# A change to a kernel

A Trainium2 kernel in Tile for eight cores. Each change is traced through the code before it is run; then its result is given, and at the end why.

## The inputs

From the reference program:

~~~python
kernel_name = 'mk_xattn_ffn_d1_seqx_r2_7ed6f2'
~~~

The reference program's inputs, by name, type and shape, before any split over the cores:

~~~text
x: bfloat16 [16, 224, 512]
ctx_1024: bfloat16 [16, 750, 512]
L0_xattn_Wq: bfloat16 [512, 512]
L0_xattn_Wk: bfloat16 [512, 512]
L0_xattn_Wv: bfloat16 [512, 512]
L0_xattn_Wo: bfloat16 [512, 512]
L0_ffn_W_sw: bfloat16 [512, 8]
L0_ffn_b_sw: bfloat16 [8]
L0_ffn_W1: bfloat16 [8, 512, 2048]
L0_ffn_b1: bfloat16 [8, 2048]
L0_ffn_W2: bfloat16 [8, 2048, 512]
L0_ffn_b2: bfloat16 [8, 512]
~~~

## The kernel

This version passes the check below.

~~~python
import contextlib
import concourse.bass as bass
from concourse import mybir
from concourse.replica_groups import get_cc_xor_peer_info
BF = mybir.dt.bfloat16
F32 = mybir.dt.float32
I32 = mybir.dt.int32
U32 = mybir.dt.uint32
ACT = mybir.ActivationFunctionType
ALU = mybir.AluOpType
ENG = mybir.EngineType
R8 = ("core_a", "core_b", "hbm")
D = 512
NB = 2
L = 224
ST = 6
SK = 125
TT = 4
TP = 112
NT = 32
FF = 2048
E = 8
LEAD = 10
CR = 1504
CN = (128, 128, 128, 64)
UN = (128, 192, 128)
NQ = 7
GROUPS = [list(range(8))]
def input_shard_spec():
    return {
        "x": (R8, None, None),
        "ctx_1024": (R8, None, None),
        "L0_ffn_W1": (R8, None, None),
        "L0_ffn_b1": (R8, None),
        "L0_ffn_W2": (R8, None, None),
        "L0_ffn_b2": (R8, None),
    }
def kernel(tc, ins, outs):
    nc = tc.nc
    out = outs[0].rearrange("b l d -> (b l) d")
    x = ins["x"].rearrange("b l d -> (b l) d")
    ctx = ins["ctx_1024"].rearrange("b s d -> (b s) d")
    wd = {n: ins["L0_xattn_W" + n] for n in "kqvo"}
    wsw = ins["L0_ffn_W_sw"]
    bsw = ins["L0_ffn_b_sw"]
    w1 = ins["L0_ffn_W1"].rearrange("e d f -> (e d) f")
    b1 = ins["L0_ffn_b1"].rearrange("e f -> (e f)")
    w2 = ins["L0_ffn_W2"].rearrange("e f d -> (e f) d")
    b2 = ins["L0_ffn_b2"]
    xr = nc.dram_tensor("xr", [E, TT, TP, D], BF)
    with (
        tc.sbuf_pool(name="const", bufs=1) as cp,
        tc.sbuf_pool(name="work", bufs=3) as wp,
        tc.psum_pool(name="ps_big", bufs=3) as pb,
        tc.psum_pool(name="ps_small", bufs=2) as psm,
    ):
        rcnt = cp.tile([2 * E, E], BF, name="rcnt")
        ridx = cp.tile([128, E, 12], F32, name="ridx")
        idx_all = cp.tile([128, E, 4], I32, name="idx_all")
        y0_all = cp.tile([TP, E, 2, D], BF, name="y0_all")
        rows_all = [cp.tile([128, E // 2, D], BF, name="rows_all%d" % q) for q in range(NQ)]
        with tc.manual_schedule(engines={ENG.PE, ENG.Activation, ENG.DVE, ENG.Pool}):
            body = _body(tc, nc, cp, wp, pb, psm, out, x, ctx, wd, wsw, bsw, w1, b1, w2, b2, xr, rcnt, ridx, idx_all, y0_all, rows_all)
            next(body)
            with tc.collective(
                replica_groups=GROUPS,
                shared_outs=[xr[:, :, :, :], rcnt[:], ridx[:], idx_all[:], y0_all[:]] + [r[:] for r in rows_all],
                sems=7 + NQ,
            ) as cc:
                with contextlib.suppress(StopIteration):
                    body.send(cc)
class Plan:
    SCORES, SIGMOID, LAG = 0.36, 1.6, 0.2
    def __init__(self):
        self.items, self.ready = [], {}
        self.pe = self.dve = self.act = 0.0
        self.banks = [0.0, 0.0]
        self.big = [0.0, 0.0, 0.0]
        self.group = 0
    def done(self, **ready):
        self.pe = self.dve = self.act = max(ready.values())
        self.ready.update(ready)
    def add(self, f, pe, dve, deps, rank, name):
        self.items.append((f, pe, dve, deps, rank, name))
    def start(self, item):
        f, pe, dve, deps, rank, name = item
        if any(d not in self.ready for d in deps):
            return None
        at = max([self.ready[d] + x for d, x in deps.items()], default=0.0)
        return max(at, self.banks[-2]) if pe else at
    def score_start(self):
        g = self.group
        if g == 24 or (g >= LEAD and "a%d" % ((g - LEAD) // 3) not in self.ready):
            return None
        b, m, tp = g // 12, (g % 12) // 3, g % 3
        deps = ["k%d%d0" % (b, m), "q%d%d" % (b, m)] + (["k%d%d1" % (b, m)] if tp else [])
        if any(d not in self.ready for d in deps):
            return None
        return max([self.ready[d] for d in deps] + self.big[-3:-1])
    def run(self, scores):
        while self.items or self.group < 24:
            s = self.score_start()
            best = None
            for item in self.items:
                at = self.start(item)
                if at is None:
                    continue
                rank = item[4] if item[1] else -1
                if isinstance(rank, tuple):
                    ahead = rank[1] - self.group // 3
                    rank = 0 if ahead <= 1 else 2 if ahead == 2 else 4
                key = (max(0.0, at - self.pe - 0.05), rank)
                if best is None or key < best[0]:
                    best = (key, item, at)
            if s is not None and (best is None or s <= self.pe + 0.05 or s - self.pe < best[0][0]):
                scores(self.group)
                self.pe = max(self.pe, s) + self.SCORES
                for _ in range(2):
                    self.act = max(self.act, self.pe + self.LAG) + self.SIGMOID / 2
                    self.big.append(self.act + 0.1)
                self.ready["s%d" % self.group] = self.act + 0.1
                self.group += 1
                continue
            assert best is not None
            f, pe, dve, deps, rank, name = best[1]
            f()
            self.items.remove(best[1])
            end = max(best[2], self.pe) + pe if pe else best[2]
            if pe:
                self.pe = end
            if dve:
                self.dve = max(self.dve, end + (self.LAG if pe else 0.0)) + dve
                end = self.dve + 0.1
            self.ready[name] = end
            if pe:
                self.banks.append(end)
def _body(tc, nc, cp, wp, pb, psm, out, x, ctx, wd, wsw, bsw, w1, b1, w2, b2, xr, rcnt, ridx, idx_all, y0_all, rows_all):
    V, S, P, G = nc.vector, nc.scalar, nc.tensor, nc.gpsimd
    pid = nc.vector.partition_id()
    pid_sp = nc.sync.partition_id()
    def to_rank0(dst, src, sem, acquire):
        for arm in tc.SwitchCoreId([ENG.Pool]):
            rank = arm.logical % 8
            masks = {r: get_cc_xor_peer_info(arm.logical - rank + r, r, node_id_4=arm.node_id_4) for r in range(8)}
            to = masks[rank]
            cc.remote_dma(dst(rank), src, remote_sem=sem, pid=to.peer_pid, routing_id=to.peer_routing_id, dma_engine_mask=to.peer_dma_mask)
            if rank == 0:
                cc.wait_inc(sem, sum(m.peer_dma_mask.bit_count() for m in masks.values()), acquire=acquire)
    early_cm = tc.sbuf_pool(name="early", bufs=1)
    ep = early_cm.__enter__()
    wT = {n: cp.tile([128, 4, D], BF, name="wT_" + n) for n in "kqvo"}
    ctxT_ = ep.tile([128, 4, CR], BF, name="ctxT")
    ctxT = ctxT_[:, :, :NB * ST * SK].rearrange("p i (b t s) -> p i b t s", b=NB, t=ST)
    ctx_end = ep.tile([128, 4, 16], BF, name="ctx_end")
    def load_wT(n, m0, m1):
        nc.sync.dma_start_transpose(out=wT[n][:, :, m0 * 128:m1 * 128], in_=wd[n][m0 * 128:m1 * 128, :])
    def load_ctxT(r0, r1):
        nc.sync.dma_start_transpose(out=ctxT_[:, :, r0:r1], in_=ctx[r0:r1, :])
    x_sb = cp.tile([TP, TT, D], BF, name="x_sb")
    x_v = x.rearrange("(j p) d -> p j d", p=TP)
    w_sb = {n: ep.tile([128, D], BF, name="w_sb_" + n) for n in "kq"}
    nc.sync.dma_start(out=x_sb[:, 0:2], in_=x_v[:, 0:2])
    nc.scalar.dma_start(out=w_sb["k"][:], in_=wd["k"][:128, :])
    nc.scalar.dma_start(out=w_sb["q"][:], in_=wd["q"][:128, :])
    nc.scalar.dma_start(out=x_sb[:, 2:4], in_=x_v[:, 2:4])
    load_ctxT(0, 384)
    load_ctxT(384, 752)
    load_wT("v", 0, 4)
    load_wT("k", 1, 4)
    load_wT("q", 1, 4)
    load_ctxT(752, 1488)
    nc.sync.dma_start_transpose(out=ctx_end[:], in_=ctx[NB * ST * SK - 16:, :])
    load_wT("o", 0, 4)
    wsw_sb = cp.tile([128, 4, E], BF, name="wsw_sb")
    nc.sync.dma_start(out=wsw_sb[:], in_=wsw.rearrange("(k p) e -> p k e", p=128))
    bsw_sb = cp.tile([TP, E], BF, name="bsw_sb")
    nc.sync.dma_start(out=bsw_sb[:], in_=bsw[:].partition_broadcast(TP))
    b1_sb = cp.tile([16, 128], BF, name="b1_sb")
    nc.sync.dma_start(out=b1_sb[:], in_=b1.rearrange("(t p) -> t p", p=128))
    b2_sb = cp.tile([128, D], BF, name="b2_sb")
    nc.sync.dma_start(out=b2_sb[:], in_=b2[0, :].partition_broadcast(128))
    w1_sb = cp.tile([128, 4, FF], BF, name="w1_sb")
    nc.sync.dma_start(out=w1_sb[:], in_=w1.rearrange("(k p) f -> p k f", p=128))
    w2_sb = cp.tile([128, 16, D], BF, name="w2_sb")
    nc.sync.dma_start(out=w2_sb[:], in_=w2.rearrange("(k p) d -> p k d", p=128))
    ident = cp.tile([128, 128], BF, name="ident")
    ones = cp.tile([128, 128], BF, name="ones")
    G.memset(ones[:], 1.0)
    G.affine_select(out=ident[:], in_=ones[:], pattern=[[1, 128]], compare_op=ALU.is_equal, fill=0.0, base=0, channel_multiplier=-1)
    mhalf = cp.tile([128, 1], F32, name="mhalf")
    G.memset(mhalf[:], -0.5)
    tri = cp.tile([128, 128], BF, name="tri")
    G.affine_select(out=tri[:], in_=ones[:], pattern=[[1, 128]], compare_op=ALU.is_ge, fill=0.0, base=0, channel_multiplier=-1)
    warm = cp.tile([1, 1], F32, name="warm")
    S.activation(out=warm[:], in_=mhalf[:1], func=ACT.Sigmoid)
    def late_consts():
        c = {}
        c["iota_e"] = cp.tile([TP, E], U32, name="iota_e")
        G.iota(c["iota_e"][:], pattern=[[1, E]], base=0, channel_multiplier=0)
        c["iota_s"] = cp.tile([TP, 448], BF, name="iota_s")
        G.iota(c["iota_s"][:], pattern=[[1, 448]], base=-224, channel_multiplier=0, allow_small_or_imprecise_dtypes=True)
        c["zero"] = cp.tile([128, 4 * 6 * E], BF, name="zero")
        G.memset(c["zero"][:], 0.0)
        c["row_p"] = cp.tile([TP, 1], F32, name="row_p")
        G.iota(c["row_p"][:], pattern=[[0, 1]], base=0, channel_multiplier=1, allow_small_or_imprecise_dtypes=True)
        tab = cp.tile([TP, NT], F32, name="tab")
        G.iota(tab[:], pattern=[[TP, NT]], base=TP, channel_multiplier=0, allow_small_or_imprecise_dtypes=True)
        c["row_t"] = cp.tile([TP, TT], F32, name="row_t")
        c["tab"] = tab
        low = cp.tile([2 * E, E], BF, name="low")
        G.memset(low[:], 1.0)
        G.affine_select(out=low[:], in_=low[:], pattern=[[2, E]], compare_op=ALU.is_ge, fill=0.0, base=-1, channel_multiplier=-1)
        c["lower"] = cp.tile([2 * E, TP], BF, name="lower")
        c["low"] = low
        c["pick"] = cp.tile([TP, 2, 2], BF, name="pick")
        G.memset(c["pick"][:], 0.0)
        for h in range(2):
            G.memset(c["pick"][:, h, h:h + 1], 1.0)
        for g in xg:
            G.memset(g[:], 0)
        for q in range(NQ):
            G.memset(rows_all[q][:].rearrange("p r d -> p (r d)").bitcast(F32), 0.0)
        return c
    xg = [cp.tile([128, D], BF, name="xg%d" % u) for u in range(4)]
    xnT = cp.tile([128, 4, TT, TP], BF, name="xnT")
    kT = ep.tile([128, 4, NB, ST, SK], BF, name="kT")
    v_sb = ep.tile([SK, NB, ST, D], BF, name="v_sb")
    qT = cp.tile([128, 4, NB, L], BF, name="qT")
    oT = cp.tile([128, 4, NB, L], BF, name="oT")
    def copy_v(o, i):
        V.tensor_copy(out=o, in_=i)
    def copy_s(o, i):
        S.copy(out=o, in_=i)
    def copy_g(o, i):
        G.tensor_copy(out=o, in_=i)
    def small(shape, dt, name):
        return psm.tile(shape, dt, name=name, tag="small")
    def big(shape, dt, name):
        return pb.tile(shape, dt, name=name, tag="big")
    def ln_stats(src, n, nm):
        st = wp.tile([128, 6], F32, name="st_" + nm, tag="st", bufs=4)
        V.bn_stats(out=st[:n], in_=src)
        mv = wp.tile([128, 2], F32, name="mv_" + nm, tag="mv", bufs=4)
        V.bn_aggr(out=mv[:n], in_=st[:n])
        ve = wp.tile([128, 1], F32, name="ve_" + nm, tag="ve", bufs=4)
        V.tensor_scalar(out=ve[:n], in0=mv[:n, 1:2], scalar1=1e-5, scalar2=None, op0=ALU.add)
        rs = wp.tile([128, 1], F32, name="rs_" + nm, tag="rs", bufs=4)
        G.tensor_tensor(out=rs[:n], in0=ve[:n], in1=mhalf[:n], op=ALU.pow)
        return mv, ve, rs
    def transpose_rows(dst, src, n, alloc=small, cp_=copy_v):
        ps = alloc([128, 4, 128], BF, "ps_r")
        for i in range(4):
            P.transpose(ps[:, i, :n], src[:, i * 128:(i + 1) * 128], ident[:n, :n])
        cp_(dst, ps[:, :, :n])
    xln = {}
    def x_stats(j):
        xln[j] = ln_stats(x_sb[:, j], TP, "x")
    def x_norm(j):
        mv, _, rs = xln.pop(j)
        xn = wp.tile([TP, D], BF, name="xn", tag="row", bufs=3)
        V.tensor_scalar(out=xn[:], in0=x_sb[:, j], scalar1=mv[:TP, 0:1], scalar2=rs[:TP], op0=ALU.subtract, op1=ALU.mult)
        xln[j] = xn
    def x_t(j, alloc=small, cp_=copy_v):
        transpose_rows(xnT[:, :, j, :], xln.pop(j), TP, alloc, cp_)
    def proj_k(b, m, hf, alloc=small, cp_=copy_v):
        ps = alloc([128, 3 * SK], F32, "ps_k")
        for i in range(4):
            P.matmul(ps[:], lhsT=wT["k"][:, i, m * 128:(m + 1) * 128], rhs=ctxT[:, i, b, hf * 3:hf * 3 + 3, :], start=(i == 0), stop=(i == 3))
        cp_(kT[:, m, b, hf * 3:hf * 3 + 3, :], ps[:])
    def proj_v(b, t, alloc=small):
        ps = alloc([SK, D], F32, "ps_v")
        for i in range(4):
            P.matmul(ps[:], lhsT=ctxT[:, i, b, t, :], rhs=wT["v"][:, i, :], start=(i == 0), stop=(i == 3))
        copy_v(v_sb[:, b, t, :], ps[:])
    def proj_q(m, b, alloc=small, cp_=copy_v):
        ps = alloc([128, L], F32, "ps_q")
        for i in range(4):
            P.matmul(ps[:], lhsT=wT["q"][:, i, m * 128:(m + 1) * 128], rhs=xnT[:, i, 2 * b:2 * b + 2, :], start=(i == 0), stop=(i == 3))
        cp_(qT[:, m, b], ps[:])
    pts = {}
    def scores(g):
        b, m, tp = g // 12, (g % 12) // 3, g % 3
        scs = [big([SK, 2, 512], F32, "sc") for _ in range(2)]
        for t2 in range(2):
            for hh in range(4):
                P.matmul(
                    scs[hh // 2][:, hh % 2, t2 * L:(t2 + 1) * L],
                    lhsT=kT[hh * 32:(hh + 1) * 32, m, b, tp * 2 + t2, :],
                    rhs=qT[hh * 32:(hh + 1) * 32, m, b, :],
                    start=True, stop=True,
                )
        pts[g] = []
        for hp in range(2):
            pt = wp.tile([SK, 2, 2, L], BF, name="pt", bufs=2 * LEAD)
            S.activation(out=pt[:].rearrange("p a b l -> p a (b l)"), in_=scs[hp][:, :, :2 * L], func=ACT.Sigmoid, scale=32.0 ** -0.5)
            pts[g].append(pt)
    o_ps = {}
    def av(g, alloc=small):
        b, m, tp = g // 12, (g % 12) // 3, g % 3
        if tp == 0:
            o_ps[0] = alloc([128, L], F32, "o_ps")
        for t2 in range(2):
            t = tp * 2 + t2
            for hh in range(4):
                P.matmul(
                    o_ps[0][hh * 32:(hh + 1) * 32, :],
                    lhsT=v_sb[:, b, t, m * 128 + hh * 32:m * 128 + (hh + 1) * 32],
                    rhs=pts[g][hh // 2][:, hh % 2, t2, :],
                    start=(t == 0), stop=(t == ST - 1),
                )
        del pts[g]
        if tp == 2:
            copy_v(oT[:, m, b, :], o_ps[0][:])
    x1f = cp.tile([TP, 2, D], F32, name="x1f")
    x1b = cp.tile([TP, TT, D], BF, name="x1b")
    norm_sc = cp.tile([TP, TT, 2], F32, name="norm_sc")
    onehot = cp.tile([TP, TT, E], BF, name="onehot")
    y0 = cp.tile([TP, 2, D], BF, name="y0")
    csum = cp.tile([TP, E], F32, name="csum")
    K = {}
    def router_consts():
        ps = small([TP, E], F32, "ps_c")
        for i in range(4):
            P.matmul(ps[:], lhsT=ones[:, :TP], rhs=wsw_sb[:, i, :], start=(i == 0), stop=(i == 3))
        copy_v(csum[:], ps[:])
    class Half:
        def __init__(self, b):
            self.b = b
            self.x1b = [x1b[:, 2 * b + lh] for lh in range(2)]
            self.x1T = [wp.tile([128, 4, TP], BF, name="x1T", bufs=2) for _ in range(2)]
            self.mv = cp.tile([TP, 2, 2], F32, name="mv%d" % b)
            self.st = cp.tile([TP, 2, 6], F32, name="st%d" % b)
            self.x1 = [None, None]
        def wo(self, lh, ps, m0, m1):
            if m0 == 0:
                P.matmul(ps, lhsT=ident[:TP, :TP], rhs=x_sb[:, 2 * self.b + lh], start=True, stop=False)
            for m in range(m0, m1):
                P.matmul(ps, lhsT=oT[:, m, self.b, lh * TP:(lh + 1) * TP], rhs=wT["o"][:, m, :], start=False, stop=(m == 3))
        def stats(self, lh, src):
            V.bn_stats(out=self.st[:, lh], in_=src)
        def scales_a(self):
            b, mv = self.b, self.mv
            for lh in range(2):
                V.bn_aggr(out=mv[:, lh], in_=self.st[:, lh])
            self.ve = cp.tile([TP, 2], F32, name="ve%d" % b)
            V.tensor_scalar(out=self.ve[:], in0=mv[:, :, 1], scalar1=1e-5, scalar2=None, op0=ALU.add)
            self.rs = cp.tile([TP, 2], F32, name="rs%d" % b)
            G.tensor_tensor(out=self.rs[:], in0=self.ve[:], in1=mhalf[:TP, 0:1].to_broadcast([TP, 2]), op=ALU.pow)
        def scales_b(self):
            b, mv = self.b, self.mv
            t0 = cp.tile([TP, 2, E], F32, name="t0%d" % b)
            V.tensor_tensor(out=t0[:], in0=csum[:].unsqueeze(1).to_broadcast([TP, 2, E]), in1=mv[:, :, 0:1].to_broadcast([TP, 2, E]), op=ALU.mult)
            std = cp.tile([TP, 2], F32, name="std%d" % b)
            V.tensor_tensor(out=std[:], in0=self.ve[:], in1=self.rs[:], op=ALU.mult)
            t1 = cp.tile([TP, 2, E], F32, name="t1%d" % b)
            V.tensor_tensor(out=t1[:], in0=bsw_sb[:].unsqueeze(1).to_broadcast([TP, 2, E]), in1=std[:].unsqueeze(2).to_broadcast([TP, 2, E]), op=ALU.mult)
            self.off = cp.tile([TP, 2, E], F32, name="off%d" % b)
            V.tensor_tensor(out=self.off[:], in0=t0[:], in1=t1[:], op=ALU.subtract)
        def scales_c(self):
            b, mv = self.b, self.mv
            sc = norm_sc[:, 2 * b:2 * b + 2]
            V.tensor_copy(out=sc[:, :, 0], in_=self.rs[:])
            V.scalar_tensor_tensor(out=sc[:, :, 1], in0=mv[:, :, 0], scalar=-1.0, in1=self.rs[:], op0=ALU.mult, op1=ALU.mult)
            self.rs1 = cp.tile([TP, 2], F32, name="rs1%d" % b)
            V.tensor_scalar(out=self.rs1[:], in0=self.rs[:], scalar1=1.0, scalar2=None, op0=ALU.add)
        def base(self, lh, src, on_act):
            scale, offset = self.rs1[:, lh:lh + 1], norm_sc[:, 2 * self.b + lh, 1:2]
            if on_act:
                S.activation(out=y0[:, lh], in_=src, func=ACT.Identity, bias=offset, scale=scale)
            else:
                G.tensor_scalar(out=y0[:, lh], in0=src, scalar1=scale, scalar2=offset, op0=ALU.mult, op1=ALU.add)
        def transposes(self, lh, alloc, cp_):
            transpose_rows(self.x1T[lh][:], self.x1b[lh], TP, alloc, cp_)
        def logits(self, alloc=small):
            lps = alloc([TP, 2, E], F32, "lps")
            for lh in range(2):
                for i in range(4):
                    P.matmul(lps[:, lh], lhsT=self.x1T[lh][:, i, :], rhs=wsw_sb[:, i, :], start=(i == 0), stop=(i == 3))
            lg = cp.tile([TP, 2, E], F32, name="lg%d" % self.b)
            V.tensor_tensor(out=lg[:], in0=lps[:], in1=self.off[:], op=ALU.subtract)
            mx = cp.tile([TP, 2, 8], F32, name="mx%d" % self.b)
            ix = cp.tile([TP, 2, 8], U32, name="ix%d" % self.b)
            for lh in range(2):
                V.max(out=mx[:, lh], in_=lg[:, lh])
            for lh in range(2):
                V.max_index(out=ix[:, lh], in_max=mx[:, lh], in_values=lg[:, lh])
            V.tensor_tensor(out=onehot[:, 2 * self.b:2 * self.b + 2], in0=K["iota_e"][:].unsqueeze(1).to_broadcast([TP, 2, E]), in1=ix[:, :, 0:1].to_broadcast([TP, 2, E]), op=ALU.is_equal)
        def send(self, lh):
            j = 2 * self.b + lh
            cc.remote_dma_broadcast_einops(xr[:, j], x1b[:, j], remote_sem=cc.sems[self.b], repeat="R p d -> S R p d")
        def send_both(self):
            j = 2 * self.b
            cc.remote_dma_broadcast_einops(xr[:, j:j + 2], x1b[:, j:j + 2], remote_sem=cc.sems[self.b], repeat="R p j d -> S R j p d")
    b1T = cp.tile([128, 16], F32, name="b1T")
    def bias_column():
        b1ps = small([128, 16], BF, "b1ps")
        P.transpose(b1ps[:], b1_sb[:], ident[:16, :16])
        copy_v(b1T[:], b1ps[:])
    halves = [None, None]
    def fin0_a(lh):
        if lh == 0:
            halves[0] = Half(0)
        hf = halves[0]
        ps = small([TP, D], F32, "ps_wo")
        hf.wo(lh, ps[:], 0, 4)
        copy_v(x1f[:, lh], ps[:])
        copy_g(hf.x1b[lh], x1f[:, lh])
        hf.stats(lh, x1f[:, lh])
    def fin0_b():
        hf = halves[0]
        hf.scales_b()
        hf.scales_c()
        for lh in range(2):
            hf.base(lh, x1f[:, lh], False)
        baseline(0)
        hf.send_both()
    def baseline(h):
        to_rank0(lambda r: y0_all[:, r], y0[:], cc.sems[5 + NQ + h], [y0_all[:]])
        dst = out.rearrange("(c h j p) d -> h j p c d", c=E, h=NB, j=2)[h]
        for j in range(2):
            for c in (0, 4):
                nc.sync.dma_start(out=dst[j, :, c:c + 4], in_=y0_all[:, c:c + 4, j], cond=(pid_sp == 0))
    def warm_pe(n):
        ps = big([128, D], F32, "ps_warm")
        for _ in range(n):
            P.matmul(ps[:], lhsT=ones[:], rhs=ones[:].unsqueeze(1).to_broadcast([128, 4, 128]), start=True, stop=True)
    warm_pe(10)
    x_stats(0)
    x_stats(1)
    x_norm(0)
    x_norm(1)
    K.update(late_consts())
    cc = yield
    transpose_rows(wT["k"][:, :, :128], w_sb["k"], 128, big, copy_s)
    proj_k(0, 0, 0, big, copy_s)
    x_t(0, big, copy_v)
    x_t(1, big, copy_v)
    transpose_rows(wT["q"][:, :, :128], w_sb["q"], 128, big, copy_s)
    proj_k(0, 0, 1, big, copy_s)
    proj_q(0, 0, big)
    def release():
        G.memset(y0_all[:, :, :, 0:1], 0.0)
        for r in rows_all:
            G.memset(r[:, 0, 0:1], 0.0)
    def own_consts():
        V.tensor_copy(out=K["row_t"][:], in_=K["tab"][:, bass.ds(pid * TT, TT)])
        V.tensor_copy(out=K["lower"][:], in_=K["low"][:, bass.ds(pid, 1)].to_broadcast([2 * E, TP]))
    plan = Plan()
    plan.done(x0=7.5, q00=8.8, k000=6.7, k001=8.2)
    plan.ready.update(wk=11.0, wq=12.6, wv=9.4, c1=16.0, wo=19.0, pool=20.0)
    for j in (2, 3):
        plan.add(lambda j=j: x_stats(j), 0, 0.75, {"pool": -1.5}, 2, "xs%d" % j)
        plan.add(lambda j=j: x_norm(j), 0, 0.35, {"xs%d" % j: 1.0, "pool": 0.6}, 2, "xn%d" % j)
        plan.add(lambda j=j: x_t(j), 0.28, 0.35, {"xn%d" % j: 0.1}, 2, "x%d" % j)
    plan.add(lambda: copy_g(ctxT_[:, :, 1488:NB * ST * SK], ctx_end[:, :, 4:]), 0, 0, {"pool": 0, "c1": 0}, 2, "ctx1")
    plan.add(own_consts, 0, 0.3, {"pool": 0}, 2, "own")
    for b in range(NB):
        for m in range(4):
            if b + m:
                x_dep = {"x2": 0, "x3": 0, "ctx1": 0.3} if b else {}
                k_dep, q_dep = {"wk": 0, **x_dep}, {"wq": 0, **x_dep}
                block = 4 * b + m
                for hf in range(2):
                    plan.add(lambda b=b, m=m, hf=hf: proj_k(b, m, hf), 0.78, 0.46, k_dep, ("block", block), "k%d%d%d" % (b, m, hf))
                    if hf == 0:
                        plan.add(lambda b=b, m=m: proj_q(m, b), 0.47, 0.3, q_dep, ("block", block), "q%d%d" % (b, m))
        for t in range(ST):
            plan.add(lambda b=b, t=t: proj_v(b, t), 1.06, 0.6, {"ctx1": 0.3} if b else {"wv": 0}, 3 if b else 1, "v%d%d" % (b, t))
        for m in range(4):
            k = 4 * b + m
            if k < 7:
                deps = {"v%d%d" % (b, t): 0 for t in range(ST)}
                deps.update(("s%d" % g, 0) for g in range(3 * k, 3 * k + 3))
                plan.add(lambda k=k: av3(k), 0.82, 0.3, deps, 1, "a%d" % k)
        if b == 0:
            plan.add(bias_column, 0.1, 0.1, {"wo": 3.0}, 5, "b1")
            plan.add(router_consts, 0.15, 0.1, {"wo": 1.0}, 2, "rc")
            for lh in range(2):
                deps = {"a%d" % k: 0 for k in range(4)}
                deps["own"] = deps["rc"] = deps["wo"] = 0
                plan.add(lambda lh=lh: fin0_a(lh), 1.35, 1.3, deps, 2, "fa%d" % lh)
            plan.add(lambda: halves[0].scales_a(), 0, 0.25, {"fa0": 0, "fa1": 0}, 2, "fs")
            plan.add(fin0_b, 0, 0.6, {"fs": 0.9}, 2, "fb")
            for lh in range(2):
                plan.add(lambda lh=lh: halves[0].transposes(lh, small, copy_v), 0.28, 0.35, {"fa%d" % lh: 2.0, "fs": 0}, 2, "ft%d" % lh)
            plan.add(lambda: halves[0].logits(), 0.25, 1.0, {"ft0": 0.1, "ft1": 0.1, "fb": 0}, 2, "fl")
    def av3(k, alloc=small):
        for g in range(3 * k, 3 * k + 3):
            av(g, alloc)
    def wo1():
        h1 = halves[1] = Half(1)
        wps.extend(small([TP, 512], F32, "wps") for _ in range(2))
        for lh in range(2):
            h1.wo(lh, wps[lh][:], 0, 3)
    wps = []
    plan.add(wo1, 2.15, 0, {item[5]: 0 for item in plan.items}, 9, "wo1")
    plan.run(scores)
    h1 = halves[1]
    release()
    warm_pe(2)
    av3(7, big)
    for lh in range(2):
        h1.wo(lh, wps[lh][:], 3, 4)
    S.activation(out=warm[:], in_=mhalf[:1], func=ACT.Gelu)
    early_cm.__exit__(None, None, None)
    late_cm = tc.sbuf_pool(name="late", bufs=2, reuse_waits="tile")
    lp = late_cm.__enter__()
    for lh in range(2):
        copy_s(h1.x1b[lh], wps[lh][:])
        h1.stats(lh, wps[lh][:])
        if lh == 0:
            h1.send(0)
    h1.scales_a()
    for lh in range(2):
        h1.transposes(lh, big, copy_v)
    h1.scales_b()
    h1.logits(big)
    cnt_ps = big([2, E], F32, "cnt_ps")
    for j in range(TT):
        P.matmul(cnt_ps[:], lhsT=K["pick"][:, j // 2, :], rhs=onehot[:, j, :], start=(j == 0), stop=(j == TT - 1))
    cnt = cp.tile([2, E], BF, name="cnt")
    copy_v(cnt[:], cnt_ps[:])
    cc.remote_dma_broadcast_einops(rcnt[:], cnt[:], remote_sem=cc.sems[2], repeat="R h e -> S (R h) e")
    h1.send(1)
    h1.scales_c()
    for lh in range(2):
        h1.base(lh, wps[lh][:], True)
    part = cp.tile([TP, TT, 3, 2], BF, name="part")
    V.tensor_copy(out=part[:, :, 0, 0], in_=K["row_t"][:])
    V.tensor_copy(out=part[:, :, 0, 1], in_=K["row_p"][:].to_broadcast([TP, TT]))
    V.tensor_copy(out=part[:, :, 1:, 0], in_=norm_sc[:])
    V.tensor_tensor(out=part[:, :, 1:, 1], in0=norm_sc[:], in1=part[:, :, 1:, 0], op=ALU.subtract)
    rh = cp.tile([TP, TT, 6, E], BF, name="rh")
    V.tensor_tensor(
        out=rh[:], in0=onehot[:].unsqueeze(2).to_broadcast([TP, TT, 6, E]),
        in1=part[:].rearrange("p t k h -> p t (k h)").unsqueeze(3).to_broadcast([TP, TT, 6, E]), op=ALU.mult,
    )
    cps = big([TP, TT, E], F32, "cps")
    P.matmul(cps[:], lhsT=tri[:TP, :TP], rhs=onehot[:], start=True, stop=False)
    for j in range(1, TT):
        P.matmul(cps[:, j:, :], lhsT=ones[:TP, :TP], rhs=onehot[:, j - 1:j, :].to_broadcast([TP, TT - j, E]), start=False, stop=False)
    cc.wait_inc(cc.sems[2], 16, acquire=[rcnt[:]])
    P.matmul(cps[:], lhsT=K["lower"][:], rhs=rcnt[:].unsqueeze(1).to_broadcast([2 * E, TT, E]), start=False, stop=True)
    tot_ps = small([1, E], F32, "tot_ps")
    P.matmul(tot_ps[:], lhsT=ones[:2 * E, :1], rhs=rcnt[:], start=True, stop=True)
    ips = big([128, 4, 3, 2, E], F32, "ips")
    P.matmul(ips[:], lhsT=ones[:], rhs=K["zero"][:], start=True, stop=False)
    u = cp.tile([TP, TT, E], F32, name="u")
    V.scalar_tensor_tensor(out=u[:], in0=cps[:], scalar=-225.0, in1=onehot[:], op0=ALU.add, op1=ALU.mult)
    pos = cp.tile([TP, TT], F32, name="pos")
    V.tensor_reduce(out=pos[:], in_=u[:], axis=mybir.AxisListType.X, op=ALU.add)
    for j in range(TT):
        oh = lp.tile([TP, 448], BF, name="oh", bufs=4)
        V.tensor_scalar(out=oh[:], in0=K["iota_s"][:], scalar1=pos[:, j:j + 1], scalar2=None, op0=ALU.is_equal)
        for u in range(4):
            P.matmul(ips[:CN[u], u], lhsT=oh[:, 128 * u:128 * u + CN[u]], rhs=rh[:, j], start=False, stop=False)
    P.matmul(ips[:], lhsT=ones[:], rhs=K["zero"][:], start=False, stop=True)
    mhi = cp.tile([128, 4, 3, E], F32, name="mhi")
    V.tensor_copy(out=mhi[:], in_=ips[:, :, :, 0])
    midx = cp.tile([128, E, 3, 4], F32, name="midx")
    V.tensor_tensor(out=midx[:].rearrange("p e k q -> p q k e"), in0=ips[:, :, :, 1], in1=mhi[:], op=ALU.add)
    warm_pe(14)
    cc.remote_dma_broadcast_einops(ridx[:], midx[:].rearrange("p e k q -> p e (k q)"), remote_sem=cc.sems[3], rearrange="R p S q -> S p R q")
    tot = cp.tile([1, E], F32, name="tot")
    copy_v(tot[:], tot_ps[:])
    most = cp.tile([1, E // 2], I32, name="most")
    V.tensor_tensor(out=most[:], in0=tot[:, 0::2], in1=tot[:, 1::2], op=ALU.max)
    cc.wait_inc(cc.sems[3], 16, acquire=[ridx[:]])
    ia = cp.tile([128, 12], F32, name="ia")
    V.tensor_reduce(out=ia[:], in_=ridx[:].rearrange("p r q -> p q r"), axis=mybir.AxisListType.X, op=ALU.add)
    idx = cp.tile([128, 4], I32, name="idx")
    V.tensor_scalar(out=idx[:], in0=ia[:, :4], scalar1=-float(TP), scalar2=None, op0=ALU.add)
    cc.wait_inc(cc.sems[0], 16, acquire=[xr[:, 0:2]])
    cc.wait_inc(cc.sems[1], 32, acquire=[xr[:, 2:4]])
    xr_rows = xr.rearrange("c j p d -> (c j p) d")
    for u in range(4):
        G.indirect_dma_start(
            out=xg[u][:CN[u]], out_offset=None, in_=xr_rows,
            in_offset=bass.IndirectOffsetOnAxis(ap=idx[:CN[u], u:u + 1].bitcast(U32), axis=0),
            bounds_check=E * TT * TP - 1, oob_is_err=False,
        )
    baseline(1)
    cc.remote_dma_broadcast_einops(idx_all[:], idx[:], remote_sem=cc.sems[4], repeat="R p q -> S p R q")
    cc.wait_inc(cc.sems[4], 16, acquire=[idx_all[:]])
    pair = cp.tile([128, E // 2, 4, 2], I32, name="pair")
    for r in range(2):
        for h in range(2):
            G.tensor_copy(out=pair[64 * r:64 * r + 64, :, :, h], in_=idx_all[64 * h:64 * h + 64, r::2])
    counts = [nc.values_load(most[:, i:i + 1], engines=[ENG.Pool], min_val=0, max_val=E * TT * TP) for i in range(E // 2)]
    gT = [lp.tile([128, 4, UN[u]], BF, name="gT%d" % u, bufs=1) for u in range(3)]
    hT = [lp.tile([128, 16, UN[u]], BF, name="hT%d" % u, bufs=1) for u in range(3)]
    x1g = {}
    def ffn_pre(c):
        n = CN[c]
        xs = lp.tile([128, D], BF, name="xs")
        V.tensor_scalar(out=xs[:n], in0=xg[c][:n], scalar1=ia[:n, 4 + c:5 + c], scalar2=ia[:n, 8 + c:9 + c], op0=ALU.mult, op1=ALU.add)
        ps = small([128, 4, 128], BF, "ps_r")
        for i in range(4):
            P.transpose(ps[:, i, :n], xs[:n, i * 128:(i + 1) * 128], ident[:n, :n])
        for u in range(3):
            s0 = sum(UN[:u])
            lo, hi = max(s0, 128 * c), min(s0 + UN[u], 128 * c + n)
            if lo < hi:
                copy_v(gT[u][:, :, lo - s0:hi - s0], ps[:, :, lo - 128 * c:hi - 128 * c])
        xq = lp.tile([128, D], F32, name="xq", bufs=3)
        V.tensor_tensor(out=xq[:n], in0=xg[c][:n], in1=b2_sb[:n], op=ALU.add)
        x1g[c] = xq
    def ffn_in(u, f0, f1):
        for f in range(f0, f1):
            ps = big([128, UN[u]], F32, "ps_h")
            for i in range(4):
                P.matmul(ps[:], lhsT=w1_sb[:, i, f * 128:(f + 1) * 128], rhs=gT[u][:, i], start=(i == 0), stop=(i == 3))
            S.activation(out=hT[u][:, f], in_=ps[:], func=ACT.Gelu, bias=b1T[:, f:f + 1])
    def ffn_out(t):
        u = next(u for u in range(3) if 64 * t < sum(UN[:u + 1]))
        s0 = 64 * t - sum(UN[:u])
        blk, r0 = t // 2, 64 * (t % 2)
        ps = small([128, D], F32, "ps_y")
        yq = lp.tile([64, D], BF, name="yq", bufs=4)
        for f in range(16):
            for c in range(2):
                P.matmul(ps[64 * c:64 * c + 64, :256], lhsT=hT[u][:, f, s0:s0 + 64], rhs=w2_sb[:, f, 256 * c:256 * c + 256], start=(f == 0), stop=(f == 15))
        for c in range(2):
            V.tensor_tensor(out=yq[:, 256 * c:256 * c + 256], in0=ps[64 * c:64 * c + 64, :256], in1=x1g[blk][r0:r0 + 64, 256 * c:256 * c + 256], op=ALU.add)
        to_rank0(lambda r: rows_all[t][64 * (r % 2):64 * (r % 2) + 64, r // 2], yq[:], cc.sems[5 + t], [rows_all[t][:]])
    def scatter(t):
        for i in range(E // 2):
            if t == 0:
                scatter_rows(t, i)
            else:
                with tc.If(counts[i] > 64 * t):
                    scatter_rows(t, i)
    def scatter_rows(t, i):
        ins_ = G.indirect_dma_start(
            out=out, out_offset=bass.IndirectOffsetOnAxis(ap=pair[:, i, t // 2, t % 2:t % 2 + 1].bitcast(U32), axis=0),
            in_=rows_all[t][:, i, :], in_offset=None,
            bounds_check=E * TT * TP - 1, oob_is_err=False,
        )
        if scattered:
            tc.declare_no_dep(ins_.ins, group="scatter", reason="scattered rows are disjoint")
        tc.add_to_no_dep_group("scatter", ins_.ins)
        scattered.append(ins_)
    scattered = []
    def finish(t):
        ffn_out(t)
        scatter(t)
    ffn_pre(0)
    ffn_in(0, 0, 16)
    ffn_pre(1)
    ffn_pre(2)
    finish(0)
    ffn_in(1, 0, 8)
    finish(1)
    ffn_in(1, 8, 16)
    ffn_pre(3)
    finish(2)
    ffn_in(2, 0, 4)
    finish(3)
    ffn_in(2, 4, 10)
    finish(4)
    ffn_in(2, 10, 16)
    finish(5)
    finish(6)
    late_cm.__exit__(None, None, None)
~~~

## The check

Each version is built for the chip and then run in the instruction-level simulator with its race detector on. The run must end, and the outputs must be finite and agree with the reference within bounds. A version can fail by a data race, a semaphore race, a deadlock, NaN or inf, wrong values, a read of memory that it has not written, or a refusal by the build. The simulator fills memory that was never written with NaN and refuses most reads of bytes that still belong to an earlier tile. Tile gives a tile its slot at its first write; tiles of one tag take their slots in the order in which the code first writes them, while other ready work may be reordered; a deadlock over slots is found when the kernel is built.

## Change 1, to the kernel above

~~~diff
--- before.py
+++ after.py
@@ -138,13 +138,14 @@
     V, S, P, G = nc.vector, nc.scalar, nc.tensor, nc.gpsimd
     pid = nc.vector.partition_id()
     pid_sp = nc.sync.partition_id()
-    def to_rank0(dst, src, sem, acquire):
+    def to_rank0(dst, src, sem, acquire, send=True, wait=True):
         for arm in tc.SwitchCoreId([ENG.Pool]):
             rank = arm.logical % 8
             masks = {r: get_cc_xor_peer_info(arm.logical - rank + r, r, node_id_4=arm.node_id_4) for r in range(8)}
             to = masks[rank]
-            cc.remote_dma(dst(rank), src, remote_sem=sem, pid=to.peer_pid, routing_id=to.peer_routing_id, dma_engine_mask=to.peer_dma_mask)
-            if rank == 0:
+            if send:
+                cc.remote_dma(dst(rank), src, remote_sem=sem, pid=to.peer_pid, routing_id=to.peer_routing_id, dma_engine_mask=to.peer_dma_mask)
+            if rank == 0 and wait:
                 cc.wait_inc(sem, sum(m.peer_dma_mask.bit_count() for m in masks.values()), acquire=acquire)
     early_cm = tc.sbuf_pool(name="early", bufs=1)
     ep = early_cm.__enter__()
@@ -350,12 +351,7 @@
             b, mv = self.b, self.mv
             t0 = cp.tile([TP, 2, E], F32, name="t0%d" % b)
             V.tensor_tensor(out=t0[:], in0=csum[:].unsqueeze(1).to_broadcast([TP, 2, E]), in1=mv[:, :, 0:1].to_broadcast([TP, 2, E]), op=ALU.mult)
-            std = cp.tile([TP, 2], F32, name="std%d" % b)
-            V.tensor_tensor(out=std[:], in0=self.ve[:], in1=self.rs[:], op=ALU.mult)
-            t1 = cp.tile([TP, 2, E], F32, name="t1%d" % b)
-            V.tensor_tensor(out=t1[:], in0=bsw_sb[:].unsqueeze(1).to_broadcast([TP, 2, E]), in1=std[:].unsqueeze(2).to_broadcast([TP, 2, E]), op=ALU.mult)
-            self.off = cp.tile([TP, 2, E], F32, name="off%d" % b)
-            V.tensor_tensor(out=self.off[:], in0=t0[:], in1=t1[:], op=ALU.subtract)
+            self.t0 = t0
         def scales_c(self):
             b, mv = self.b, self.mv
             sc = norm_sc[:, 2 * b:2 * b + 2]
@@ -377,7 +373,10 @@
                 for i in range(4):
                     P.matmul(lps[:, lh], lhsT=self.x1T[lh][:, i, :], rhs=wsw_sb[:, i, :], start=(i == 0), stop=(i == 3))
             lg = cp.tile([TP, 2, E], F32, name="lg%d" % self.b)
-            V.tensor_tensor(out=lg[:], in0=lps[:], in1=self.off[:], op=ALU.subtract)
+            tl = cp.tile([TP, 2, E], F32, name="tl%d" % self.b)
+            V.tensor_tensor(out=tl[:], in0=lps[:], in1=self.t0[:], op=ALU.subtract)
+            for lh in range(2):
+                V.scalar_tensor_tensor(out=lg[:, lh], in0=tl[:, lh], scalar=self.rs[:, lh:lh + 1], in1=bsw_sb[:], op0=ALU.mult, op1=ALU.add)
             mx = cp.tile([TP, 2, 8], F32, name="mx%d" % self.b)
             ix = cp.tile([TP, 2, 8], U32, name="ix%d" % self.b)
             for lh in range(2):
@@ -414,8 +413,10 @@
             hf.base(lh, x1f[:, lh], False)
         baseline(0)
         hf.send_both()
-    def baseline(h):
-        to_rank0(lambda r: y0_all[:, r], y0[:], cc.sems[5 + NQ + h], [y0_all[:]])
+    def baseline(h, send=True, wait=True):
+        to_rank0(lambda r: y0_all[:, r], y0[:], cc.sems[5 + NQ + h], [y0_all[:]], send, wait)
+        if not wait:
+            return
         dst = out.rearrange("(c h j p) d -> h j p c d", c=E, h=NB, j=2)[h]
         for j in range(2):
             for c in (0, 4):
@@ -505,14 +506,14 @@
     early_cm.__exit__(None, None, None)
     late_cm = tc.sbuf_pool(name="late", bufs=2, reuse_waits="tile")
     lp = late_cm.__enter__()
-    for lh in range(2):
-        copy_s(h1.x1b[lh], wps[lh][:])
-        h1.stats(lh, wps[lh][:])
-        if lh == 0:
-            h1.send(0)
+    copy_s(h1.x1b[0], wps[0][:])
+    h1.stats(1, wps[1][:])
+    h1.send(0)
+    copy_s(h1.x1b[1], wps[1][:])
+    h1.stats(0, wps[0][:])
     h1.scales_a()
     for lh in range(2):
-        h1.transposes(lh, big, copy_v)
+        h1.transposes(lh, big, copy_s)
     h1.scales_b()
     h1.logits(big)
     cnt_ps = big([2, E], F32, "cnt_ps")
@@ -559,6 +560,9 @@
     V.tensor_copy(out=mhi[:], in_=ips[:, :, :, 0])
     midx = cp.tile([128, E, 3, 4], F32, name="midx")
     V.tensor_tensor(out=midx[:].rearrange("p e k q -> p q k e"), in0=ips[:, :, :, 1], in1=mhi[:], op=ALU.add)
+    seen = cp.tile([2 * E, E], BF, name="seen")
+    G.tensor_copy(out=seen[:], in_=rcnt[:])
+    baseline(1, wait=False)
     warm_pe(14)
     cc.remote_dma_broadcast_einops(ridx[:], midx[:].rearrange("p e k q -> p e (k q)"), remote_sem=cc.sems[3], rearrange="R p S q -> S p R q")
     tot = cp.tile([1, E], F32, name="tot")
@@ -579,7 +583,7 @@
             in_offset=bass.IndirectOffsetOnAxis(ap=idx[:CN[u], u:u + 1].bitcast(U32), axis=0),
             bounds_check=E * TT * TP - 1, oob_is_err=False,
         )
-    baseline(1)
+    baseline(1, send=False)
     cc.remote_dma_broadcast_einops(idx_all[:], idx[:], remote_sem=cc.sems[4], repeat="R p q -> S p R q")
     cc.wait_inc(cc.sems[4], 16, acquire=[idx_all[:]])
     pair = cp.tile([128, E // 2, 4, 2], I32, name="pair")
@@ -590,21 +594,25 @@
     gT = [lp.tile([128, 4, UN[u]], BF, name="gT%d" % u, bufs=1) for u in range(3)]
     hT = [lp.tile([128, 16, UN[u]], BF, name="hT%d" % u, bufs=1) for u in range(3)]
     x1g = {}
-    def ffn_pre(c):
+    xs = {}
+    def normed(c):
         n = CN[c]
-        xs = lp.tile([128, D], BF, name="xs")
-        V.tensor_scalar(out=xs[:n], in0=xg[c][:n], scalar1=ia[:n, 4 + c:5 + c], scalar2=ia[:n, 8 + c:9 + c], op0=ALU.mult, op1=ALU.add)
+        xs[c] = lp.tile([128, D], BF, name="xs", bufs=4)
+        V.tensor_scalar(out=xs[c][:n], in0=xg[c][:n], scalar1=ia[:n, 4 + c:5 + c], scalar2=ia[:n, 8 + c:9 + c], op0=ALU.mult, op1=ALU.add)
+    def to_gT(c):
+        n = CN[c]
         ps = small([128, 4, 128], BF, "ps_r")
         for i in range(4):
-            P.transpose(ps[:, i, :n], xs[:n, i * 128:(i + 1) * 128], ident[:n, :n])
+            P.transpose(ps[:, i, :n], xs[c][:n, i * 128:(i + 1) * 128], ident[:n, :n])
         for u in range(3):
             s0 = sum(UN[:u])
             lo, hi = max(s0, 128 * c), min(s0 + UN[u], 128 * c + n)
             if lo < hi:
                 copy_v(gT[u][:, :, lo - s0:hi - s0], ps[:, :, lo - 128 * c:hi - 128 * c])
-        xq = lp.tile([128, D], F32, name="xq", bufs=3)
-        V.tensor_tensor(out=xq[:n], in0=xg[c][:n], in1=b2_sb[:n], op=ALU.add)
-        x1g[c] = xq
+    def residual(c):
+        n = CN[c]
+        x1g[c] = lp.tile([128, D], F32, name="xq", bufs=4)
+        V.tensor_tensor(out=x1g[c][:n], in0=xg[c][:n], in1=b2_sb[:n], op=ALU.add)
     def ffn_in(u, f0, f1):
         for f in range(f0, f1):
             ps = big([128, UN[u]], F32, "ps_h")
@@ -644,15 +652,24 @@
     def finish(t):
         ffn_out(t)
         scatter(t)
-    ffn_pre(0)
-    ffn_in(0, 0, 16)
-    ffn_pre(1)
-    ffn_pre(2)
+    normed(0)
+    to_gT(0)
+    normed(1)
+    normed(2)
+    ffn_in(0, 0, 6)
+    to_gT(1)
+    residual(0)
+    ffn_in(0, 6, 12)
+    to_gT(2)
+    normed(3)
+    ffn_in(0, 12, 16)
+    to_gT(3)
     finish(0)
+    for c in (1, 2, 3):
+        residual(c)
     ffn_in(1, 0, 8)
     finish(1)
     ffn_in(1, 8, 16)
-    ffn_pre(3)
     finish(2)
     ffn_in(2, 0, 4)
     finish(3)
~~~

### Trace

1. Hunks in order.
 - `to_rank0` gains `send` and `wait` flags; `sem` and `acquire` are unchanged.
 - `scales_b` drops `std`, `t1` and `off`, and keeps `self.t0`.
 - `logits` adds `tl` and two `scalar_tensor_tensor` instructions writing `lg`.
 - `baseline` gains the flags and returns before the output DMAs when `wait` is false.
 - The half-1 tail reorders `stats` against `copy_s`, and moves the x1T evacuation to ScalarE.
 - `seen` is added on GpSimd, then `baseline(1, wait=False)` before the `ridx` broadcast; `baseline(1, send=False)` stays at the old place.
 - `ffn_pre` becomes `normed`, `to_gT` and `residual`; `xs` goes from 2 to 4 slots and `xq` from 3 to 4. The final sequence changes.

2. Logits arithmetic. Before, `lg = lps - (t0 - bsw*std)`, with `std = ve*rs`, the square root of the variance plus 1e-5. Now `tl = lps - t0`, and `lg = tl*rs + bsw`. That is the old value times the positive `rs`, so the largest entry keeps its index up to fp32 rounding. `lg` feeds only `V.max` and `V.max_index`; `norm_sc` comes from `scales_c`. The scalar `self.rs[:, lh:lh + 1]` is fp32 [112,1], the inputs start at partition 0, and only `lps` is in PSUM, as a single PSUM input. Equivalent.

3. Who writes `self.t0` and `self.rs` first? For half 0, `fin0_b` calls `scales_b`, and item "fl" depends on "fb"; `rs` comes from `scales_a` in "fs". For half 1, `scales_a`, `scales_b` and `logits` run in that order. `self.ve` is still read by the `pow`. No name is left without a writer.

4. Half-1 tail. `wps[0]` and `wps[1]` are [112,512] fp32, 2048 bytes each, one bank each in the two "small" slots. ScalarE reads `wps[0]` while VectorE reads `wps[1]`: different banks. Then `copy_s` of `wps[1]` meets `stats(1, ...)`, and `stats(0, ...)` meets the copy of `wps[0]`. Could both engines collide in one bank? Tile orders same-bank accesses by two engines within a tensor, and no circular order arises: the second ScalarE instruction waits for the first VectorE one, and the second VectorE one for the first ScalarE one. `self.st[:, lh]` is still filled for both before `bn_aggr`. `h1.send(0)` reads `x1b[:, 2]`, written just before.

5. The x1T evacuation by `copy_s` reads bf16 PSUM and writes bf16 SBUF. The Trainium skill's PSUM page allows ScalarE reads of any dtype there. The "big" slot is released after the ScalarE copy; `logits(big)` and `cnt_ps` follow on three slots. `base(..., True)` on ScalarE still comes later and frees `wps` before `tot_ps` takes a small slot. No ring.

6. The early baseline send. `y0_all` is one buffer for both halves: [112, 8, 2, 512]. Could a rank write half 1 into core 0's `y0_all` while core 0's four half-0 output DMAs still read it? Core 0 runs `G.memset(y0_all[:, :, :, 0:1], 0.0)` in `release()`, which touches column 0 of every (c, j) row, so it overlaps all four DMA reads and must wait for them. After it on the GpSimd queue stands the `pow` of `h1.scales_a()`, on the same 112 partitions. `logits` reads `rs`, `onehot` reads `ix`, `cnt` reads `onehot` through the matmul, and the `rcnt` broadcast sends `cnt`. So core 0's count leaves after the memset and hence after the reads.

7. The sender's side of that chain. `cc.wait_inc(cc.sems[2], 16, acquire=[rcnt[:]])` precedes `G.tensor_copy(out=seen[:], in_=rcnt[:])`, which makes GpSimd itself wait for counts from every rank, core 0 included. The send follows on the manually scheduled GpSimd queue, so it is not issued before the wait is met. `seen` is [16,8] bf16 in SBUF, and `rcnt` is SBUF: legal for GpSimd. `seen` is never read, which is harmless. The removed reliance on `sems[3]` is thus replaced by an earlier message.

8. Contents of `y0` at the send. Both `h1.base(lh, ..., True)` calls on ScalarE stand earlier in the code and write `y0[:, 0]` and `y0[:, 1]`; the send reads all of `y0[:]`. Those base writes must in turn follow the half-0 send's read of `y0`, an ordinary dependency that is unchanged. Nothing writes `y0` afterwards.

9. Semaphore values. Half 0 uses `cc.sems[5 + NQ]`, index 12; half 1 uses index 13; `sems=7 + NQ` gives 14. Each rank sends once on index 13 (`send=True, wait=False`) and core 0 waits once (`send=False`) for the sum of mask bit counts over 8 ranks. One set of increments meets one wait. On ranks 1 to 7 the second switch has empty arms; no printed line objects to that.

10. Deadlock check across ranks. GpSimd blocks at `seen` on counts, which every rank sends before its own `seen`. The `ridx` send comes afterwards and needs only `midx`. Core 0 waits on index 13 after the gathers; all ranks sent it before their `ridx`. No cycle.

11. After that wait, `acquire=[y0_all[:]]` precedes the output DMAs, and scatters into `out` follow them in code. No local access to `y0_all` falls between the send and the wait.

12. FFN tiles. `gT[0]` covers rows 0–127, all from c=0. `gT[1]` covers 128–319: c=1 gives 128 columns and c=2 gives 64, and `to_gT(2)` precedes `ffn_in(1, ...)`. `gT[2]` covers 320–447: 64 columns from c=2 and 64 from c=3, and `to_gT(3)` precedes `finish(0)`. `xs[c]` is written by `normed(c)` before every `to_gT(c)`: 0, 1, 2, then 3.

13. Residuals. `finish(0)` uses block 0, written by `residual(0)`. `finish(1)` is block 0, `finish(2)` and `finish(3)` block 1, `finish(6)` block 3; `residual(1..3)` follow `finish(0)`. Four `xq` and four `xs` slots mean no reuse.

14. Small PSUM slots: `tot_ps`, four `ps_r`, then `ps_y`, over two slots. Each `ps_r` is released by VectorE copies standing before the next ones, and `normed(3)` waits only for `xg[3]` and `ia`. PE and VectorE orders agree; no ring.

15. Space: `late` is oh 3584 + gT 3584 + hT 14336 + xs 4096 + xq 8192 + yq 4096 = 37888 bytes. `early` is 12032 + 128 + 2048 + 12000 + 12288 = 38496. `late` still fits below the peak `early` set, and `cp` loses six tiny tiles against three new ones. `reuse_waits="tile"` orders late writes after early readers.

16. Weighing. No fault follows from the printed lines. The riskiest new access is the remote write of half 1 into core 0's `y0_all`; the `seen` copy of `rcnt`, joined to the `release()` memset, closes it. A residual doubt lies in empty switch arms and how the collective tracks the split send. The forecast is a pass.

Verdict before the run: it passes the check (chance of passing: 86 in 100).

### Result

The version passed the check.

## Why change 1 passed

A near version failed with a data race:

~~~text
concourse.bass_interp.WorkerRaceCondition: Worker process crashed during simulation: 1 (exit code 1)
Worker 1 raised bass_rust.RaceCondition: Multi-core race on y0_all_109: prior op issued by core 7, current op issued by core 7 (detected on core 0)
WRITE(y0_all_109) without proper synchronization with prior op WRITE(y0_all_109) that updates collective_12_88 to 8, but this WRITE only waited on collective_12_88 >= 0.
[cut]
~~~

From that version to this one:

~~~diff
--- before.py
+++ after.py
@@ -561,4 +561,6 @@
     midx = cp.tile([128, E, 3, 4], F32, name="midx")
     V.tensor_tensor(out=midx[:].rearrange("p e k q -> p q k e"), in0=ips[:, :, :, 1], in1=mhi[:], op=ALU.add)
+    seen = cp.tile([2 * E, E], BF, name="seen")
+    G.tensor_copy(out=seen[:], in_=rcnt[:])
     baseline(1, wait=False)
     warm_pe(14)
~~~

The likeliest break was the early half-1 send. It lands in the same core 0 `y0_all` bytes as the half-0 send, and nothing local to core 7 tells it that core 0 has taken half 0.

The near version lacked only `seen`. Its message shows a core 7 `WRITE(y0_all_109)` that should have followed core 7's earlier write at count 8, but waited on `>= 0`. Core 7 writes core 0's `y0_all` only in its two `baseline` sends, so they are the pair.

`cc.wait_inc(cc.sems[2], 16, acquire=[rcnt[:]])` executes nothing; it makes later accesses of `rcnt` wait. Without `seen`, those were matmul operands on PE, and the Pool send was not behind them. `G.tensor_copy(out=seen[:], in_=rcnt[:])` is a read of `rcnt` on Pool, so the send queued behind it waits for core 0's counts.

Core 0's counts carry the rest. The `release()` memset writes `y0_all`, so it waits for half 0's arrival and for the four output DMAs. The `pow` in `h1.scales_a()` follows on Pool and leads through `rs`, `logits` and `onehot` to `cnt`.

Before the change, `baseline(1)` stood behind gathers reading `idx`, which comes from all ranks' `ridx`. The rule comes from the code, the message and the tools' settled facts.

On a chip. No chip run of this version is shown, and a pass in the simulator leaves that open.

The trace in hindsight. The forecast was right. Steps 6 and 7 decided it: the memset-to-`cnt` chain on core 0, and `seen` putting the sender's Pool queue behind `rcnt`.

Step 10 is false in "Core 0 waits on index 13 after the gathers": this `cc.wait_inc` holds no engine. Later accesses of `y0_all`, here the four output DMAs, wait for that count.

The byte totals 37888 and 38496, the 14 semaphores and the six-against-three tile count recompute correctly. The result settles the doubts in steps 9 and 16 about empty arms and the split send.

To carry over. When a remote send into a reused peer buffer is moved earlier, check that an instruction ahead of it on the sending queue waits, directly or through another engine, for a message which the receiver could send only after finishing with the old contents; a declared `wait_inc` by default holds no queue.
